# A change to a kernel

A Trainium2 kernel in raw Bass. Each change is traced through the code before it is run; then its result is given, and at the end why.

## The inputs

From the reference program:

~~~python
kernel_name = 'mk_adj_resnorm_d1_adj_r2_fb9445'
_drawn_inputs = setup_inputs
def setup_inputs(seed: int=0):
    np.random.seed(seed)
    _w = jnp.asarray
    def _rec_inputs():
        import jax
        import jax.numpy as jnp
        _gk = jax.random.key(seed)
        x = -9.806e-05 + 1 * jax.random.normal(jax.random.fold_in(_gk, 1), (4096, 64), jnp.float32)
        _w = (1.0 + jnp.arange(4096, dtype=jnp.float32)) ** (-0.5)
        _w = _w / _w.mean()
        _pij = jnp.clip(0.000488281 * _w[:, None] * _w[None, :], 0.0, 1.0)
        _a = jax.random.uniform(jax.random.fold_in(_gk, 2), (4096, 4096)) < _pij
        adj = _a.astype(jnp.int32)
        return (x, adj)
    x, adj = _rec_inputs()
    def _L0_gnn_setup():
        import jax, jax.numpy as jnp
        import numpy as np
        ALPHA = 0.2
        NEG_BIG = -9000000000000000.0
        key = jax.random.key(seed)
        k1, k2, k3, k4, k5 = jax.random.split(key, 5)
        N, M, F_in, F_out = (4096, 4096, 64, 64)
        item_embs = jax.random.normal(k1, (N, F_in), dtype=jnp.float32)
        entity_embs = jax.random.normal(k2, (M, F_in), dtype=jnp.float32)
        adj = jax.random.randint(k3, (N, M), 0, 2, dtype=jnp.int32)
        W = jax.random.normal(k4, (F_in, F_out), dtype=jnp.float32)
        a = jax.random.normal(k5, (2 * F_out, 1), dtype=jnp.float32)
        return {'item_embs': item_embs, 'entity_embs': entity_embs, 'adj': adj, 'W': W, 'a': a}
    _L0_gnn_all = _L0_gnn_setup()
    _L0_gnn_in = {k: v for k, v in _L0_gnn_all.items() if k in ('entity_embs', 'W', 'a')}
    del _L0_gnn_all
    return {'x': x, 'adj': adj, 'L0_gnn_entity_embs': _L0_gnn_in['entity_embs'], 'L0_gnn_W': _L0_gnn_in['W'], 'L0_gnn_a': _L0_gnn_in['a']}
def setup_inputs(seed=0):
    import zlib
    import numpy as np
    out = dict(_drawn_inputs(seed))
    spreads = {}
    factors = {}
    for name, (base, spread) in spreads.items():
        noise = np.random.default_rng([zlib.crc32(name.encode()), seed]).standard_normal(out[name].shape)
        drawn = base * np.exp(spread * noise) if base else spread * noise
        out[name] = jnp.asarray(drawn.astype(out[name].dtype))
    for name, factor in factors.items():
        out[name] = (out[name] * factor).astype(out[name].dtype)
    return out
~~~

## The kernel

This version passes the check below. Parts that the changes do not touch are left out, as marked.

~~~python
import numpy as np
import concourse.bass as bass
from concourse import mybir
from contextlib import ExitStack
P = 128
N, M, F = 4096, 4096, 64
SIZES = (4, 6, 8, 8, 6)
T = max(SIZES)
NG = len(SIZES)
TILE0 = [sum(SIZES[:g]) for g in range(NG)]
NT = N // P
NB = M // P
STEPS = NG * NB
PAIRS = STEPS // 2
GROUP_PAIRS = NB // 2
# ... lines 16 to 30 stand in the diff
Q = 32
QUADS = P // Q
ALPHA = 0.2
CLEAR = 120.0
# ... lines 35 to 49 stand in the diff
    def rows(a, g):
        part = a[P * TILE0[g]:P * (TILE0[g] + SIZES[g]), :]
        return part.rearrange("(p t) m -> p t m", p=P)
    ctx = ExitStack()
    with ctx:
        def sb(name, shape, dt):
            return ctx.enter_context(nc.sbuf_tensor(name, shape, dt))
        def ps(name, shape, dt):
            return ctx.enter_context(nc.psum_tensor(name, shape, dt))
        def sem(name):
            return ctx.enter_context(nc.semaphore(name))
        raw = sb("raw", [P, RAWS, T, P * CHUNK], bf16)
# ... lines 62 to 86 stand in the diff
        qneg = sb("qneg", [P, NB], fp32)
        place = sb("place", [P, NB], fp32)
# ... lines 89 to 98 left out
        pcol = sb("pcol", [P, NT], fp32)
# ... lines 100 to 102 left out
        qmin_neg = sb("qmin_neg", [P, 1], fp32)
        qinv = sb("qinv", [P, 1], fp32)
        qstep = sb("qstep", [P, 1], fp32)
        qbase = sb("qbase", [P, 1], fp32)
        empty = sb("empty", [P, NT], fp32)
# ... lines 108 to 134 stand in the diff
        out_done = sem("out_done")
        ident_done = sem("ident_done")
        iota_done = sem("iota_done")
        stack_done = sem("stack_done")
        const_done = sem("const_done")
        wa_mm = sem("wa_mm")
        wa_done = sem("wa_done")
# ... lines 142 to 147 left out
        qg_mm = sem("qg_mm")
        qg_done = sem("qg_done")
# ... lines 150 to 159 stand in the diff
        p_all_mm = sem("p_all_mm")
        shift_step = sem("shift_step")
# ... lines 162 to 168 stand in the diff
        hist_copied = sem("hist_copied")
        spread_mm = sem("spread_mm")
        st_step = sem("st_step")
        d_done = sem("d_done")
        row_mm = sem("row_mm")
        drow_done = sem("drow_done")
        x_done = sem("x_done")
        z_done = sem("z_done")
        w_done = sem("w_done")
        w_used = sem("w_used")
        acc_free = sem("acc_free")
        turn_sums_mm = sem("turn_sums_mm")
# ... lines 181 to 196 stand in the diff
            return P * SIZES[g]
        def half(g):
            return SIZES[g] // 2
        def fourth(g):
            return -(-SIZES[g] // QUADS)
        def fourths(g):
            return [(k, t, min(fourth(g), SIZES[g] - t)) for k, t in enumerate(range(0, SIZES[g], fourth(g)))]
        def features_at(g, t):
            at = P * (t % half(g)) + F * (t // half(g))
            return slice(at, at + F)
        def made_by(s):
            if s < 0:
# ... lines 209 to 232 stand in the diff
            def load(n):
                g, c = divmod(n, NB // CHUNK)
                if n >= RAWS:
# ... lines 236 to 335 stand in the diff
                part = wts[:, i % SLOTS, 0:cols(g)]
# ... lines 337 to 382 stand in the diff
                    s = NB * g + b
                    for j in range(made_by(s - 1), made_by(s)):
# ... lines 385 to 398 stand in the diff
            e_last = e[:, 0:SIZES[NG - 1], :]
            act.activation(e_last, e_last, ACT.Exp).then_inc(last_elu_done, 1)
        @block.vector
        def _(dve):
            dve.memset(onesf[:, :], 1.0).then_inc(const_done, 1)
            dve.memset(mhalf[:, :], -0.5).then_inc(const_done, 1)
            dve.memset(code_bias[:, :], -FLOOR * LN2).then_inc(const_done, 1)
            dve.memset(ent_sb[:, :, F:FA], 1.0).then_inc(const_done, 1)
            dve.wait_ge(const_done, 1)
            dve.wait_ge(w_in, 16)
# ... lines 409 to 425 stand in the diff
                dve.wait_ge(qcol_step, 2)
                dve.tensor_reduce(qm[:, 0:1], qcol[:, :], AX.X, ALU.max).then_inc(qm_done, 1)
                dve.tensor_scalar(qneg[:, :], qcol[:, :], -1.0, None, ALU.mult).then_inc(qcol_step, 1)
                dve.wait_ge(qcol_step, 3)
                dve.tensor_reduce(qm[:, 1:2], qneg[:, :], AX.X, ALU.max).then_inc(qm_done, 1)
                dve.tensor_scalar(q_bend[:, :], qcol[:, :], ALPHA - 1, None, ALU.mult)
            def q_scale():
# ... lines 433 to 439 stand in the diff
                dve.wait_ge(qg_done, 1)
                dve.tensor_tensor(qabs[:, :], qg[:, 0:1], qg[:, 1:2], ALU.max)
                dve.tensor_tensor(qrange[:, :], qg[:, 0:1], qg[:, 1:2], ALU.add).then_inc(q_step, 1)
                dve.wait_ge(q_step, 1)
                dve.tensor_scalar(margin[:, :], qrange[:, :], 0.01, 1e-6, ALU.mult, ALU.add).then_inc(q_step, 1)
# ... lines 445 to 447 left out
                dve.tensor_tensor(qmin_neg[:, :], qg[:, 1:2], margin[:, :], ALU.add)
                dve.scalar_tensor_tensor(qrange[:, :], margin[:, :], 2.0, qrange[:, :], ALU.mult, ALU.add).then_inc(q_step, 1)
                dve.wait_ge(q_step, 4)
                dve.tensor_scalar(qstep[:, :], qrange[:, :], 1.0 / (CODES * SPAN), None, ALU.mult)
# ... lines 452 to 458 stand in the diff
                dve.wait_ge(q_step, 7)
                dve.wait_ge(iota_done, 1)
                dve.tensor_tensor(offs, place[:, :].unsqueeze(2).to_broadcast([P, NB, CODES]),
                                  steps_k[:, :].unsqueeze(1).to_broadcast([P, NB, CODES]), ALU.subtract).then_inc(offs_done, 1)
                dve.wait_ge(offs_done, 1)
                dve.tensor_scalar(offs, offs, 1.0, None, ALU.min).then_inc(offs_done, 1)
                dve.tensor_scalar(steps_key[:, :], steps_k[:, :], SPAN, None, ALU.mult)
                for c in range(2):
# ... lines 467 to 475 stand in the diff
                dve.tensor_reduce(p_all[0:1, :], misc[0:1, 320:320 + P], AX.X, ALU.max).then_inc(p_all_done, 1)
            def find_shift():
                dve.wait_ge(p_all_mm, 1)
                dve.tensor_scalar(reach[:, :], misc[:, 448:449], qg[:, 0:1], 0.0, ALU.add, ALU.max).then_inc(shift_step, 1)
                dve.tensor_scalar(shift[:, :], qg[:, 0:1], ALPHA, CLEAR, ALU.mult, ALU.add).then_inc(shift_step, 1)
# ... lines 481 to 484 left out
            def decode(g):
# ... lines 486 to 488 left out
                found = misc[:, 0:CODES * m].rearrange("p (t k) -> p t k", k=CODES)
                key_of = lambda a: a[:, 0:m, :]
                dve.wait_ge(spread_mm, g + 1)
# ... lines 492 to 502 stand in the diff
                dve.wait_ge(st_step, n + 4)
                dve.tensor_tensor(st[:, 1, 0:m], st[:, 0, 0:m], pcol[:, s], ALU.add).then_inc(st_step, 1)
                dve.wait_ge(st_step, n + 5)
                dve.tensor_scalar(st[:, 2, 0:m], st[:, 1, 0:m], 0.0, 1 - ALPHA, ALU.max, ALU.mult).then_inc(st_step, 1)
                dve.wait_ge(st_step, n + 6)
                dve.scalar_tensor_tensor(st[:, 2, 0:m], st[:, 0, 0:m], ALPHA, st[:, 2, 0:m], ALU.mult, ALU.add).then_inc(st_step, 1)
                dve.wait_ge(st_step, n + 7)
# ... lines 510 to 653 stand in the diff
            def add_hist(j):
                g, pair = divmod(j, GROUP_PAIRS)
                n = P * half(g)
# ... lines 657 to 663 stand in the diff
                    i = 2 * j + k
                    for c in range(2):
                        to = Q * (2 * c + k)
                        ins = pe.matmul(hist[to:to + Q, 0:n], codes[:, i % NB, :], mask[:, i % RING, n * c:n * c + n],
                                        start=(pair == 0), stop=(pair == GROUP_PAIRS - 1))
                ins.then_inc(hist_mm, 1)
# ... lines 670 to 675 stand in the diff
                    ins = pe.matmul(misc[:, 2 * CODES * r:2 * CODES * r + 2 * CODES], hist_sb[:, P * r:P * r + P],
                                    stack[:, :, :].rearrange("p c k -> p (c k)"), start=True, stop=True)
                ins.then_inc(spread_mm, 1)
            def make_row(g):
                pe.wait_ge(d_done, g + 1)
                for t in range(SIZES[g]):
                    ins = pe.transpose(row_ps[:, P * t:P * t + P], dcol[:, t:t + 1].to_broadcast([P, P]), ident[:, :])
                ins.then_inc(row_mm, 1)
# ... lines 684 to 694 stand in the diff
                    for f in range(2):
                        to = F * k + Q * f
                        pe.matmul(acc[0][to:to + Q, 0:n], ent_sb[:, b, Q * f:Q * f + Q], part[:, n * k:n * k + n],
# ... lines 698 to 715 left out
            def turn_back(g):
                if g + 1 < NG:
                    pe.wait_ge(sums_taken, g + 1)
                else:
                    pe.wait_ge(drow_done, NG)
# ... lines 721 to 752 stand in the diff
            for g in range(NG):
                for b in range(NB):
                    s = NB * g + b
# ... lines 756 to 761 stand in the diff
                        turn_back(g - 1)
                    if g + 1 < NG and b == SPREAD_AT:
                        spread_hist(g + 1)
                    if g + 1 < NG and b == ROW_AT:
# ... lines 766 to 777 left out
    parts = [x[P * a:P * (a + n)].reshape(P, n, F).transpose(2, 1, 0).reshape(F, P * n) for a, n in zip(TILE0, SIZES)]
    xT = np.concatenate(parts, axis=1)
    ent_blocks = ent.reshape(NB, P, F).transpose(1, 0, 2)
    turned_in = np.concatenate([ent.T, xT], axis=0)
# ... lines 782 to 791 left out
~~~

## The check

Each version is built for the chip and then run in the instruction-level simulator with its race detector on. The run must end, and the outputs must be finite and agree with the reference within bounds. A version can fail by a data race, a semaphore race, a deadlock, NaN or inf, wrong values, a read of memory that it has not written, or a refusal by the build. The simulator fills memory that was never written with NaN and refuses most reads of bytes that still belong to an earlier tile.

## Change 1, to the kernel above

~~~diff
--- before.py
+++ after.py
@@ -16,15 +16,14 @@
 CHUNK = 8
 CHUNKS = STEPS // CHUNK
 RAWS = 3
-PIECE = 4
 RING = 40
 SLOTS = 5
-XS = 3
+XS = 4
 LAG = 3
-PARTS = 6
 CODES = 32
 SPAN = 128.0
 FLOOR = 100.0
+LIFT = 40.0
 LN2 = 0.6931471805599453
 SUM_BLOCKS = 7
 FA = F + 1
@@ -35,15 +34,16 @@
 EPS = 1e-5
 ACC_AT = 3
 TURN_SUMS_AT = 6
-SUMS_AT = 7
 TURN_BACK_AT = 10
-FEATS_AT = 11
-ELU_AT = 14
+ELU_AT = 15
 HIST_COPY_AT = 27
 SPREAD_AT = 29
 DECODE_AT = 28
 ROW_AT = 31
-DROW_AT = 30
+DROW_AT = 31
+P_ROWS_AT = range(2, 23, 3)
+SUMS_AT = 23
+SUMS_TAKEN_AT = 27
 def attention_layernorm(nc, x, adj, ent_blocks, turned_in, weights_in, out):
     fp32, bf16, i32 = mybir.dt.float32, mybir.dt.bfloat16, mybir.dt.int32
     ALU, ACT, AX = mybir.AluOpType, mybir.ActivationFunctionType, mybir.AxisListType
@@ -62,25 +62,21 @@
         mask = sb("mask", [P, RING, P * T], bf16)
         pb = sb("pb", [P, N], fp32)
         ent_sb = sb("ent_sb", [P, NB, FA], fp32)
-        x_sb = sb("x_sb", [P, T, F], fp32)
+        x_sb = sb("x_sb", [P, NT, F], fp32)
         wts = sb("wts", [P, SLOTS, P * T], fp32)
         xm = sb("xm", [P, XS, P * T], bf16)
         drow = sb("drow", [P, 2, P * T], bf16)
         codes = sb("codes", [P, NB, CODES], bf16)
         ident = sb("ident", [P, P], bf16)
         w_sb = sb("w_sb", [F, 2 * F + 2], fp32)
-        a_rep = sb("a_rep", [F, 2, P], fp32)
-        p_rep = sb("p_rep", [P, P], fp32)
-        wa2_row = sb("wa2_row", [P, F], fp32)
+        wa_row = sb("wa_row", [P, 2, F], fp32)
         onesf = sb("onesf", [P, P], fp32)
         identf = sb("identf", [P, P], fp32)
         stack = sb("stack", [P, 2, CODES], fp32)
         steps_k = sb("steps_k", [P, CODES], fp32)
         steps_key = sb("steps_key", [P, CODES], fp32)
         code_bias = sb("code_bias", [P, 1], fp32)
-        hist_sb = sb("hist_sb", [P, P * T // 2], fp32)
         above = sb("above", [P, T, CODES], fp32)
-        keys = sb("keys", [P, T, CODES], fp32)
         acc_sb = sb("acc_sb", [P, P * T // 2], fp32)
         wsum_sb = sb("wsum_sb", [P, 2 * P], fp32)
         qcol = sb("qcol", [P, NB], fp32)
@@ -108,27 +104,24 @@
         st = sb("st", [P, 4, T], fp32)
         dcol = sb("dcol", [P, T], bf16)
         ent_sum = sb("ent_sum", [P, FA], fp32)
-        h = sb("h", [P, T, FA], fp32)
         e = sb("e", [P, T, F], fp32)
         y = sb("y", [P, T, F], fp32)
         total = sb("total", [P, T], fp32)
-        minus1 = sb("minus1", [P, T], fp32)
         mean = sb("mean", [P, T], fp32)
         var = sb("var", [P, T], fp32)
         rstd = sb("rstd", [P, T], fp32)
         mhalf = sb("mhalf", [P, T], fp32)
-        y_out = sb("y_out", [P, T, F], fp32)
         ent_wa2 = wts[:, 0:2, :].rearrange("p s (b f) -> p (s b) f", f=F)
         offs = wts[:, 2, 0:NB * CODES].rearrange("p (b k) -> p b k", k=CODES)
-        turned = mask[F:2 * F, RING - 8:RING, :].rearrange("p s n -> p (s n)").bitcast(fp32)
+        a_rep = wts[0:F, 4, 0:2 * P].rearrange("f (k m) -> f k m", k=2)
+        hist_sb = acc_sb
+        x_wa1 = mask[:, RING - 8:RING - 4, :].rearrange("p s n -> p (s n)").bitcast(fp32).rearrange("p (t f) -> p t f", f=F)
         pairs = [ps(f"pairs{i}", [P, 2, P * T], bf16) for i in range(2)]
         acc = [ps(f"acc{i}", [P, 512], fp32) for i in range(2)]
         hist = ps("hist", [P, 512], fp32)
         misc = ps("misc", [P, 512], fp32)
         row_ps = misc[:, :].bitcast(bf16)
-        p_bank = [acc[0], acc[1], hist]
         w_in = sem("w_in")
-        x_turned_in = [sem(f"x_turned_in{k}") for k in range(2)]
         ent_in = sem("ent_in")
         adj_in = [sem(f"adj_in{i}") for i in range(RAWS)]
         x_in = sem("x_in")
@@ -150,10 +143,9 @@
         q_step = sem("q_step")
         offs_done = sem("offs_done")
         codes_done = sem("codes_done")
+        pcol_step = sem("pcol_step")
         p_mm = sem("p_mm")
         p_rows = sem("p_rows")
-        pcol_mm = sem("pcol_mm")
-        pcol_done = sem("pcol_done")
         p_top_done = sem("p_top_done")
         p_top_mm = sem("p_top_mm")
         p_all_done = sem("p_all_done")
@@ -162,7 +154,6 @@
         bias_done = sem("bias_done")
         sum_mm = sem("sum_mm")
         sum_done = sem("sum_done")
-        clamp_done = sem("clamp_done")
         pair_mm = sem("pair_mm")
         mask_done = sem("mask_done")
         hist_mm = sem("hist_mm")
@@ -181,16 +172,15 @@
         sums_taken = sem("sums_taken")
         turn_back_mm = sem("turn_back_mm")
         feats_taken = sem("feats_taken")
-        ep_step = sem("ep_step")
+        fin_step = sem("fin_step")
         att_done = sem("att_done")
-        elu_step = sem("elu_step")
         elu_done = sem("elu_done")
+        var_done = sem("var_done")
+        rstd_done = sem("rstd_done")
         y_done = sem("y_done")
         last_step = sem("last_step")
         last_att_done = sem("last_att_done")
         last_elu_done = sem("last_elu_done")
-        last_var_done = sem("last_var_done")
-        last_rstd_done = sem("last_rstd_done")
         last_done = sem("last_done")
         block = ctx.enter_context(nc.Block())
         def cols(g):
@@ -209,24 +199,18 @@
                 return GROUP_PAIRS
             first = NB - (RING - NB)
             return min(PAIRS, (s + RING) // 2 if s >= first else GROUP_PAIRS + GROUP_PAIRS * s // first)
-        def pieces_of(pair):
-            return 2 * pair // PIECE + 1
         @block.sync
         def _(sp):
             sp.dma_start(w_sb[:, :], weights_in).then_inc(w_in, 16)
             sp.dma_start(ent_sb[:, :, 0:F], ent_blocks).then_inc(ent_in, 16)
-            for k in range(2):
-                part = slice(N // 2 * k, N // 2 * (k + 1))
-                sp.dma_start(turned[:, part], turned_in[F:2 * F, part]).then_inc(x_turned_in[k], 16)
-            sp.dma_start(x_sb[:, 0:SIZES[0], :], rows(x, 0)).then_inc(x_in, 16)
+            for g in range(NG):
+                sp.dma_start(x_sb[:, TILE0[g]:TILE0[g] + SIZES[g], :], rows(x, g)).then_inc(x_in, 16)
             for g in range(NG):
                 if g < NG - 1:
                     sp.wait_ge(y_done, g + 1)
                 else:
                     sp.wait_ge(last_done, 1)
-                sp.dma_start(rows(out, g), y_out[:, 0:SIZES[g], :]).then_inc(out_done, 16)
-                if g + 1 < NG:
-                    sp.dma_start(x_sb[:, 0:SIZES[g + 1], :], rows(x, g + 1)).then_inc(x_in, 16)
+                sp.dma_start(rows(out, g), y[:, 0:SIZES[g], :]).then_inc(out_done, 16)
             sp.wait_ge(out_done, 16 * NG)
         @block.gpsimd
         def _(pool):
@@ -236,100 +220,50 @@
                     pool.wait_ge(pair_mm, (n - RAWS + 1) * CHUNK // 2)
                 pool.dma_start(raw[:, n % RAWS, 0:SIZES[g], :],
                                rows(adj, g)[:, :, P * CHUNK * c:P * CHUNK * (c + 1)]).then_inc(adj_in[n % RAWS], 16)
-            chained = [0]
-            def chain(ins):
-                chained[0] += 1
-                ins.then_inc(ep_step, 1)
-                pool.wait_ge(ep_step, chained[0])
-            def add_up(to_sum, src, n):
-                width = F // 2
-                while width:
-                    to = e[:, 0:n, 0:width] if width > 1 else to_sum[:, 0:n].unsqueeze(2)
-                    chain(pool.tensor_tensor(to, src[:, 0:n, 0:width], src[:, 0:n, width:2 * width], ALU.add))
-                    src, width = e, width // 2
-            def finish(g, part):
+            def deviation(g):
                 n = SIZES[g]
-                y_g, e_g, x_gr = y[:, 0:n, :], e[:, 0:n, :], x_sb[:, 0:n, :]
-                small = lambda a: a[:, 0:n]
-                spread = lambda a: a[:, 0:n].unsqueeze(2).to_broadcast([P, n, F])
-                if part == 0:
-                    h_g, none = h[:, 0:n, 0:F], empty[:, TILE0[g]:TILE0[g] + n]
-                    pool.wait_ge(d_done, g + 1)
-                    pool.wait_ge(sum_done, 1)
-                    chain(pool.tensor_tensor(e_g, ent_sum[:, 0:F].unsqueeze(1).to_broadcast([P, n, F]),
-                                             none.unsqueeze(2).to_broadcast([P, n, F]), ALU.mult))
-                    chain(pool.tensor_scalar(small(total), none, float(M), 0.0, ALU.mult, ALU.add))
-                    pool.wait_ge(sums_taken, g + 1)
-                    chain(pool.tensor_tensor(small(total).unsqueeze(2), small(total).unsqueeze(2), h[:, 0:n, F:FA], ALU.add))
-                    chain(pool.tensor_tensor(small(total), small(total), small(minus1), ALU.pow))
-                    pool.wait_ge(feats_taken, g + 1)
-                    chain(pool.tensor_tensor(h_g, h_g, e_g, ALU.add))
-                    pool.wait_ge(x_in, 16 * (g + 1))
-                    chain(pool.tensor_tensor(y_g, h_g, spread(total), ALU.mult))
-                    pool.tensor_tensor(y_g, y_g, x_gr, ALU.add).then_inc(att_done, 1)
-                elif part == 1:
-                    pool.wait_ge(elu_done, g + 1)
-                    chain(pool.tensor_tensor(y_g, y_g, e_g, ALU.add))
-                    chain(pool.tensor_tensor(y_g, y_g, x_gr, ALU.add))
-                elif part == 2:
-                    add_up(mean, y, n)
-                    chain(pool.tensor_scalar(small(mean), small(mean), 1.0 / F, 0.0, ALU.mult, ALU.add))
-                elif part == 3:
-                    chain(pool.tensor_tensor(y_g, y_g, spread(mean), ALU.subtract))
-                    chain(pool.tensor_tensor(e_g, y_g, y_g, ALU.mult))
-                elif part == 4:
-                    add_up(var, e, n)
-                    chain(pool.tensor_scalar(small(var), small(var), 1.0 / F, EPS, ALU.mult, ALU.add))
-                    chain(pool.tensor_tensor(small(rstd), small(var), small(mhalf), ALU.pow))
-                else:
-                    if g >= 1:
-                        pool.wait_ge(out_done, 16 * g)
-                    pool.tensor_tensor(y_out[:, 0:n, :], y_g, spread(rstd), ALU.mult).then_inc(y_done, 1)
+                pool.wait_ge(var_done, g + 1)
+                pool.tensor_tensor(rstd[:, 0:n], var[:, 0:n], mhalf[:, 0:n], ALU.pow).then_inc(rstd_done, 1)
             pool.wait_ge(w_in, 16)
             load(0)
             pool.iota(steps_k[:, :], [[1, CODES]], base=0, channel_multiplier=0,
                       allow_small_or_imprecise_dtypes=True).then_inc(iota_done, 1)
             pool.memset(ident[:, :], 0.0).then_inc(ident_done, 1)
             pool.memset(identf[:, :], 0.0).then_inc(ident_done, 1)
-            pool.memset(minus1[:, :], -1.0).then_inc(ident_done, 1)
-            pool.wait_ge(ident_done, 3)
+            pool.wait_ge(ident_done, 2)
             pool.affine_select(out=identf[:, :], in_=identf[:, :], compare_op=ALU.not_equal, fill=1.0,
                                base=0, pattern=[[-1, P]], channel_multiplier=1).then_inc(ident_done, 1)
             pool.affine_select(out=ident[:, :], in_=ident[:, :], compare_op=ALU.not_equal, fill=1.0,
                                base=0, pattern=[[-1, P]], channel_multiplier=1).then_inc(ident_done, 1)
             for n in range(1, RAWS):
                 load(n)
-            parts = []
-            for g in range(NG - 1):
-                first = (g + 1) * (NB // CHUNK) + (RING - NB) // CHUNK + RAWS + 4
-                parts += [(first + part // 2, g, part) for part in range(PARTS)]
             for n in range(RAWS, CHUNKS):
                 load(n)
-                while parts and parts[0][0] <= n:
-                    finish(*parts.pop(0)[1:])
-            for _, g, part in parts:
-                finish(g, part)
-            n = SIZES[NG - 1]
-            pool.wait_ge(last_var_done, 1)
-            pool.tensor_tensor(rstd[:, 0:n], var[:, 0:n], mhalf[:, 0:n], ALU.pow).then_inc(last_rstd_done, 1)
+                g, k = divmod(n - RAWS - (RING + 24) // CHUNK, NB // CHUNK)
+                if k == 2 and 0 <= g < NG - 2:
+                    deviation(g)
+            for g in range(NG - 2, NG):
+                deviation(g)
         @block.scalar
         def _(act):
             act.wait_ge(const_done, 2)
             act.activation(rstd[:, :], mhalf[:, :], ACT.Exp)
             def p_row(c):
                 act.wait_ge(p_mm, c + 1)
-                act.activation(pb[:, 512 * c:512 * c + 512], p_bank[c % 3][:, :], ACT.Copy,
-                               scale=1 - ALPHA).then_inc(p_rows, 1)
+                act.activation(pb[:, 512 * c:512 * c + 512], misc[:, :], ACT.Copy, scale=1 - ALPHA).then_inc(p_rows, 1)
             def store_pair(j):
                 i = 2 * j
                 act.wait_ge(pair_mm, j + 1)
                 if i >= RING:
-                    act.wait_ge(x_done, i + 2 - RING)
+                    act.wait_ge(x_done, (i - RING) // 2 + 1)
                 n = cols(i // NB)
-                act.activation(mask[:, i % RING:i % RING + 2, 0:n], pairs[j % 2][:, :, 0:n], ACT.Copy).then_inc(mask_done, 1)
+                act.activation(mask[:, i % RING:i % RING + 2, 0:n], pairs[j % 2][:, :, 0:n], ACT.Relu,
+                               scale=2.0 ** LIFT).then_inc(mask_done, 1)
             def copy_hist(g):
                 n = P * half(g)
                 act.wait_ge(hist_mm, GROUP_PAIRS * (g + 1))
+                if g >= 2:
+                    act.wait_ge(turn_back_mm, g - 1)
                 act.activation(hist_sb[:, 0:n], hist[:, 0:n], ACT.Copy).then_inc(hist_copied, 1)
             def weights(g, b):
                 i = NB * g + b
@@ -337,46 +271,33 @@
                 act.wait_ge(z_done, i + 1)
                 act.activation(part, part, ACT.Exp, bias=q_bias[:, b:b + 1]).then_inc(w_done, 1)
             def elu(g):
-                y_g, e_g = y[:, 0:SIZES[g], :], e[:, 0:SIZES[g], :]
+                e_g = e[:, 0:SIZES[g], :]
                 act.wait_ge(att_done, g + 1)
-                act.activation(e_g, y_g, ACT.Relu, scale=-1.0).then_inc(elu_step, 1)
-                act.wait_ge(elu_step, 2 * g + 1)
-                act.activation(e_g, e_g, ACT.Exp, scale=-1.0).then_inc(elu_step, 1)
-                act.activation(y_g, y_g, ACT.Relu)
-                act.wait_ge(elu_step, 2 * g + 2)
-                act.activation(e_g, e_g, ACT.Copy, bias=-1.0).then_inc(elu_done, 1)
+                act.activation(e_g, e_g, ACT.Exp).then_inc(elu_done, 1)
+            def take_row(g):
+                act.wait_ge(row_mm, g + 1)
+                if g >= 2:
+                    act.wait_ge(x_done, GROUP_PAIRS * (g - 1))
+                act.activation(drow[:, g % 2, 0:cols(g)], row_ps[:, 0:cols(g)], ACT.Copy).then_inc(drow_done, 1)
             def take_acc(g):
                 act.wait_ge(w_used, NB * (g + 1))
                 if g:
                     act.wait_ge(turn_back_mm, g)
+                act.wait_ge(spread_mm, min(g + 2, NG))
                 rows_of_sums = Q * len(fourths(g))
                 act.activation(acc_sb[:, 0:P * half(g)], acc[0][:, 0:P * half(g)], ACT.Copy)
                 act.activation(wsum_sb[0:rows_of_sums, 0:P * fourth(g)], acc[1][0:rows_of_sums, 0:P * fourth(g)],
                                ACT.Copy).then_inc(acc_free, 1)
-            def take_sums(g):
-                act.wait_ge(turn_sums_mm, g + 1)
-                if g:
-                    act.wait_ge(y_done, g)
-                for k, t, n in fourths(g):
-                    ins = act.activation(h[:, t:t + n, F:FA],
-                                         misc[:, 0:QUADS * n].rearrange("p (c k) -> p c k", k=QUADS)[:, :, k:k + 1], ACT.Copy)
-                ins.then_inc(sums_taken, 1)
-            def take_feats(g):
-                act.wait_ge(turn_back_mm, g + 1)
-                m = half(g)
-                for k in range(2):
-                    ins = act.activation(h[:, m * k:m * k + m, 0:F],
-                                         misc[:, 0:P * m].rearrange("p (t f) -> p t f", f=P)[:, :, F * k:F * k + F], ACT.Copy)
-                ins.then_inc(feats_taken, 1)
-            for c in range(8):
-                p_row(c)
-            for j in range(2):
+            for j in range(4):
                 store_pair(j)
             act.wait_ge(offs_done, 2)
             act.activation(codes[:, :, :], offs, ACT.Exp, bias=code_bias[:, :], scale=SPAN * LN2).then_inc(codes_done, 1)
-            for j in range(2, GROUP_PAIRS):
+            for j in range(4, GROUP_PAIRS):
                 store_pair(j)
+                if j == 10:
+                    p_row(0)
             copy_hist(0)
+            take_row(0)
             act.wait_ge(bias_done, 1)
             for g in range(NG):
                 for b in range(NB):
@@ -385,14 +306,14 @@
                         store_pair(j)
                     if g and b == ACC_AT:
                         take_acc(g - 1)
-                    if g and b == SUMS_AT:
-                        take_sums(g - 1)
-                    if g and b == FEATS_AT:
-                        take_feats(g - 1)
+                    if g == 0 and b in P_ROWS_AT:
+                        p_row(1 + P_ROWS_AT.index(b))
                     if g and b == ELU_AT:
                         elu(g - 1)
                     if g + 1 < NG and b == HIST_COPY_AT:
                         copy_hist(g + 1)
+                    if g + 1 < NG and b == DROW_AT:
+                        take_row(g + 1)
                     weights(g, b)
             take_acc(NG - 1)
             act.wait_ge(last_att_done, 1)
@@ -409,17 +330,11 @@
             dve.tensor_tensor(a_rep[:, :, :], onesf[0:F, :].unsqueeze(1).to_broadcast([F, 2, P]),
                               w_sb[:, 2 * F:2 * F + 2].unsqueeze(2).to_broadcast([F, 2, P]), ALU.mult).then_inc(rep_done, 1)
             dve.wait_ge(wa_mm, 1)
-            dve.tensor_copy(p_rep[F:2 * F, :], acc[0][F:2 * F, 0:P]).then_inc(wa_done, 1)
-            dve.tensor_copy(wa2_row[:, :], acc[0][:, 2 * P:2 * P + F]).then_inc(wa_done, 1)
-            dve.wait_ge(wa_done, 2)
-            def clamp(k):
-                n, part = divmod(k, CHUNK // PIECE)
-                dve.wait_ge(adj_in[n % RAWS], 16 * (n // RAWS + 1))
-                piece = raw[:, n % RAWS, 0:SIZES[n // (NB // CHUNK)], P * PIECE * part:P * PIECE * (part + 1)]
-                dve.tensor_scalar(piece, piece, 1.0, 0.0, ALU.min, ALU.max).then_inc(clamp_done, 1)
+            dve.tensor_copy(wa_row[:, :, :], acc[0][:, 0:2 * F].rearrange("p (k f) -> p k f", f=F)).then_inc(wa_done, 1)
+            dve.wait_ge(wa_done, 1)
             def q_columns():
                 dve.wait_ge(ent_in, 16)
-                dve.tensor_tensor(ent_wa2[:, :, :], ent_sb[:, :, 0:F], wa2_row[:, :].unsqueeze(1).to_broadcast([P, NB, F]),
+                dve.tensor_tensor(ent_wa2[:, :, :], ent_sb[:, :, 0:F], wa_row[:, 1, :].unsqueeze(1).to_broadcast([P, NB, F]),
                                   ALU.mult).then_inc(qcol_step, 1)
                 dve.wait_ge(qcol_step, 1)
                 dve.tensor_reduce(qcol[:, :], ent_wa2[:, :, :], AX.X, ALU.add).then_inc(qcol_step, 1)
@@ -433,7 +348,7 @@
                 dve.wait_ge(qm_mm, 1)
                 dve.tensor_reduce(q_two[:, :], misc[0:2, 0:P], AX.X, ALU.max).then_inc(q_two_done, 1)
                 dve.wait_ge(q_two_done, 1)
-                dve.wait_ge(ident_done, 4)
+                dve.wait_ge(ident_done, 3)
                 dve.tensor_scalar(q_diag[:, :], identf[0:2, 0:2], q_two[:, :], None, ALU.mult).then_inc(q_diag_done, 1)
                 dve.wait_ge(qg_mm, 1)
                 dve.tensor_copy(qg[:, :], misc[:, P:P + 2]).then_inc(qg_done, 1)
@@ -452,7 +367,7 @@
                 dve.tensor_scalar(qrange[:, :], qrange[:, :], 1.0 / CODES, None, ALU.mult).then_inc(q_step, 1)
                 dve.wait_ge(q_step, 5)
                 dve.reciprocal(qinv[:, :], qrange[:, :])
-                dve.scalar_tensor_tensor(qbase[:, :], qstep[:, :], FLOOR - 127.0, qmin_neg[:, :], ALU.mult,
+                dve.scalar_tensor_tensor(qbase[:, :], qstep[:, :], FLOOR - LIFT - 127.0, qmin_neg[:, :], ALU.mult,
                                          ALU.subtract).then_inc(q_step, 1)
                 dve.wait_ge(q_step, 6)
                 dve.tensor_scalar(place[:, :], qcol[:, :], qmin_neg[:, :], qinv[:, :], ALU.add, ALU.mult).then_inc(q_step, 1)
@@ -467,9 +382,12 @@
                     dve.tensor_tensor(stack[:, c, :], identf[:, 2 * Q * c:2 * Q * c + Q], identf[:, 2 * Q * c + Q:2 * Q * c + 2 * Q],
                                       ALU.add).then_inc(stack_done, 1)
             def p_columns():
-                dve.wait_ge(pcol_mm, 1)
-                dve.tensor_copy(pcol[:, :], misc[:, 256:256 + NT]).then_inc(pcol_done, 1)
-                dve.wait_ge(pcol_done, 1)
+                dve.wait_ge(x_in, 16 * NG)
+                dve.tensor_tensor(x_wa1[:, :, :], x_sb[:, :, :], wa_row[:, 0, :].unsqueeze(1).to_broadcast([P, NT, F]),
+                                  ALU.mult).then_inc(pcol_step, 1)
+                dve.wait_ge(pcol_step, 1)
+                dve.tensor_reduce(pcol[:, :], x_wa1[:, :, :], AX.X, ALU.add).then_inc(pcol_step, 1)
+                dve.wait_ge(pcol_step, 2)
                 dve.tensor_reduce(p_top[:, :], pcol[:, :], AX.X, ALU.max).then_inc(p_top_done, 1)
             def p_highest():
                 dve.wait_ge(p_top_mm, 1)
@@ -492,11 +410,11 @@
                 dve.scalar_tensor_tensor(key_of(above), found, 0.0, steps_key[:, :].unsqueeze(1).to_broadcast([P, m, CODES]),
                                          ALU.is_gt, ALU.mult).then_inc(st_step, 1)
                 dve.wait_ge(st_step, n + 1)
-                dve.scalar_tensor_tensor(key_of(keys), found.bitcast(i32), 2.0 ** -23, key_of(above), ALU.mult,
+                dve.scalar_tensor_tensor(key_of(above), found.bitcast(i32), 2.0 ** -23, key_of(above), ALU.mult,
                                          ALU.add).then_inc(st_step, 1)
                 dve.wait_ge(st_step, n + 2)
                 dve.tensor_reduce(st[:, 3, 0:m].rearrange("p (c r) -> p r c", c=2),
-                                  key_of(keys).rearrange("p (r c) k -> p r c k", c=2), AX.X, ALU.max).then_inc(st_step, 1)
+                                  key_of(above).rearrange("p (r c) k -> p r c k", c=2), AX.X, ALU.max).then_inc(st_step, 1)
                 dve.wait_ge(st_step, n + 3)
                 dve.tensor_scalar(empty[:, s], st[:, 3, 0:m], 1.0, None, ALU.is_le)
                 dve.tensor_scalar(st[:, 0, 0:m], st[:, 3, 0:m], qstep[:, :], qbase[:, :], ALU.mult, ALU.add).then_inc(st_step, 1)
@@ -510,144 +428,164 @@
                 if g:
                     dve.wait_ge(row_mm, g)
                 dve.tensor_scalar(dcol[:, 0:m], st[:, 2, 0:m], -1.0, shift[:, :], ALU.mult, ALU.add).then_inc(d_done, 1)
-            def take_row(g):
-                dve.wait_ge(row_mm, g + 1)
-                if g >= 2:
-                    dve.wait_ge(x_done, NB * (g - 1))
-                dve.tensor_copy(drow[:, g % 2, 0:cols(g)], row_ps[:, 0:cols(g)]).then_inc(drow_done, 1)
-            def masked(i):
+            def masked(j):
+                i = 2 * j
                 g, n = i // NB, cols(i // NB)
-                dve.wait_ge(mask_done, i // 2 + 1)
+                dve.wait_ge(mask_done, j + 1)
                 dve.wait_ge(drow_done, g + 1)
                 if i >= XS:
-                    dve.wait_ge(z_done, i - XS + 1)
-                dve.tensor_tensor(xm[:, i % XS, 0:n], mask[:, i % RING, 0:n], drow[:, g % 2, 0:n], ALU.mult).then_inc(x_done, 1)
+                    dve.wait_ge(z_done, i - XS + 2)
+                dve.tensor_tensor(xm[:, i % XS:i % XS + 2, 0:n], mask[:, i % RING:i % RING + 2, 0:n],
+                                  drow[:, g % 2, 0:n].unsqueeze(1).to_broadcast([P, 2, n]), ALU.min).then_inc(x_done, 1)
             def exponents(g, b):
                 i, n = NB * g + b, cols(g)
                 if i >= SLOTS:
                     dve.wait_ge(w_used, i - SLOTS + 1)
-                dve.wait_ge(x_done, i + 1)
+                dve.wait_ge(x_done, i // 2 + 1)
                 dve.scalar_tensor_tensor(wts[:, i % SLOTS, 0:n], pb[:, P * TILE0[g]:P * TILE0[g] + n], q_bend[:, b:b + 1],
                                          xm[:, i % XS, 0:n], ALU.max, ALU.add).then_inc(z_done, 1)
-            def finish_last():
-                g, n = NG - 1, SIZES[NG - 1]
-                y_g, e_g, x_gr = y[:, 0:n, :], e[:, 0:n, :], x_sb[:, 0:n, :]
+            fin = [0]
+            def fin_wait():
+                dve.wait_ge(fin_step, fin[0])
+            def fin_inc(ins):
+                fin[0] += 1
+                ins.then_inc(fin_step, 1)
+            def totals(g, sums):
+                k, c, n = len(fourths(g)), fourth(g), SIZES[g]
+                order = lambda a: a.rearrange("p (k c) -> p k c", c=c)
+                dve.wait_ge(turn_sums_mm, g + 1)
+                ins = dve.scalar_tensor_tensor(order(total[:, 0:n]), order(empty[:, TILE0[g]:TILE0[g] + n]), float(M),
+                                               sums[:, 0:QUADS * c].rearrange("p (c k) -> p k c", k=QUADS)[:, 0:k, :],
+                                               ALU.mult, ALU.add)
+                ins.then_inc(sums_taken, 1)
+                dve.wait_ge(sums_taken, g + 1)
+                fin_inc(dve.reciprocal(total[:, 0:n], total[:, 0:n]))
+            def features(g):
+                dve.wait_ge(turn_back_mm, g + 1)
+                dve.wait_ge(sum_done, 1)
+                if g:
+                    dve.wait_ge(out_done, 16 * g)
+                for t in range(SIZES[g]):
+                    row = TILE0[g] + t
+                    ins = dve.scalar_tensor_tensor(y[:, t, :], ent_sum[:, 0:F], empty[:, row:row + 1],
+                                                   misc[:, features_at(g, t)], ALU.mult, ALU.add)
+                ins.then_inc(feats_taken, 1)
+                dve.wait_ge(feats_taken, g + 1)
+            def finish(g, part):
+                n = SIZES[g]
+                y_g, e_g, x_gr = y[:, 0:n, :], e[:, 0:n, :], x_sb[:, TILE0[g]:TILE0[g] + n, :]
                 spread = lambda a: a[:, 0:n].unsqueeze(2).to_broadcast([P, n, F])
-                chained = [0]
-                def chain(ins):
-                    chained[0] += 1
-                    ins.then_inc(last_step, 1)
-                    dve.wait_ge(last_step, chained[0])
-                dve.wait_ge(y_done, g)
-                dve.wait_ge(turn_sums_mm, g + 1)
-                for k, t0, m in fourths(g):
-                    for c in range(m):
-                        t, row, at = t0 + c, TILE0[g] + t0 + c, QUADS * c + k
-                        dve.scalar_tensor_tensor(h[:, t, F:FA], ent_sum[:, F:FA], empty[:, row:row + 1],
-                                                 hist[:, at:at + 1], ALU.mult, ALU.add)
-                dve.wait_ge(turn_back_mm, g + 1)
-                for t in range(n):
-                    row = TILE0[g] + t
-                    ins = dve.scalar_tensor_tensor(h[:, t, 0:F], ent_sum[:, 0:F], empty[:, row:row + 1],
-                                                   misc[:, features_at(g, t)], ALU.mult, ALU.add)
-                chain(ins)
-                chain(dve.reciprocal(total[:, 0:n], h[:, 0:n, F]))
-                dve.wait_ge(x_in, 16 * (g + 1))
-                chain(dve.tensor_tensor(y_g, h[:, 0:n, 0:F], spread(total), ALU.mult))
-                chain(dve.tensor_tensor(y_g, y_g, x_gr, ALU.add))
-                dve.tensor_scalar(e_g, y_g, 0.0, None, ALU.min).then_inc(last_att_done, 1)
-                chain(dve.scalar_tensor_tensor(y_g, y_g, 0.0, x_gr, ALU.max, ALU.add))
-                dve.wait_ge(last_elu_done, 1)
-                chain(dve.scalar_tensor_tensor(y_g, e_g, -1.0, y_g, ALU.add, ALU.add))
-                chain(dve.tensor_reduce(mean[:, 0:n], y_g, AX.X, ALU.add))
-                chain(dve.scalar_tensor_tensor(y_g, spread(mean), -1.0 / F, y_g, ALU.mult, ALU.add))
-                chain(dve.tensor_tensor(e_g, y_g, y_g, ALU.mult))
-                chain(dve.tensor_reduce(var[:, 0:n], e_g, AX.X, ALU.add))
-                dve.tensor_scalar(var[:, 0:n], var[:, 0:n], 1.0 / F, EPS, ALU.mult, ALU.add).then_inc(last_var_done, 1)
-                dve.wait_ge(last_rstd_done, 1)
-                dve.wait_ge(out_done, 16 * g)
-                dve.tensor_tensor(y_out[:, 0:n, :], y_g, spread(rstd), ALU.mult).then_inc(last_done, 1)
+                if part == 0:
+                    totals(g, misc if g + 1 < NG else hist)
+                elif part == 1:
+                    features(g)
+                elif part == 2:
+                    fin_wait()
+                    fin_inc(dve.tensor_tensor(y_g, y_g, spread(total), ALU.mult))
+                elif part == 3:
+                    fin_wait()
+                    fin_inc(dve.tensor_tensor(y_g, y_g, x_gr, ALU.add))
+                elif part == 4:
+                    fin_wait()
+                    dve.tensor_scalar(e_g, y_g, 0.0, None, ALU.min).then_inc(att_done, 1)
+                    fin_inc(dve.scalar_tensor_tensor(y_g, y_g, 0.0, x_gr, ALU.max, ALU.add))
+                elif part == 5:
+                    fin_wait()
+                    dve.wait_ge(elu_done, g + 1)
+                    fin_inc(dve.scalar_tensor_tensor(y_g, e_g, -1.0, y_g, ALU.add, ALU.add))
+                elif part == 6:
+                    fin_wait()
+                    fin_inc(dve.tensor_reduce(mean[:, 0:n], y_g, AX.X, ALU.add))
+                elif part == 7:
+                    fin_wait()
+                    fin_inc(dve.scalar_tensor_tensor(y_g, spread(mean), -1.0 / F, y_g, ALU.mult, ALU.add))
+                elif part == 8:
+                    fin_wait()
+                    fin_inc(dve.tensor_tensor(e_g, y_g, y_g, ALU.mult))
+                elif part == 9:
+                    fin_wait()
+                    fin_inc(dve.tensor_reduce(var[:, 0:n], e_g, AX.X, ALU.add))
+                elif part == 10:
+                    fin_wait()
+                    dve.tensor_scalar(var[:, 0:n], var[:, 0:n], 1.0 / F, EPS, ALU.mult, ALU.add).then_inc(var_done, 1)
+                else:
+                    dve.wait_ge(rstd_done, g + 1)
+                    dve.tensor_tensor(y_g, y_g, spread(rstd), ALU.mult).then_inc(
+                        y_done if g + 1 < NG else last_done, 1)
             q_columns()
             q_scale()
-            clamped = [0]
-            def clamp_to(pair):
-                while clamped[0] < min(pieces_of(pair), STEPS // PIECE):
-                    clamp(clamped[0])
-                    clamped[0] += 1
-            clamp_to(3)
             p_columns()
-            clamp_to(5)
             p_highest()
-            clamp_to(7)
             find_shift()
-            dve.wait_ge(sum_mm, 1)
-            dve.tensor_reduce(ent_sum[:, :], acc[1][:, 0:FA * SUM_BLOCKS].rearrange("p (b f) -> p f b", f=FA),
-                              AX.X, ALU.add).then_inc(sum_done, 1)
-            clamp_to(GROUP_PAIRS - 1)
             decode(0)
-            take_row(0)
-            dve.wait_ge(p_rows, 8)
+            dve.wait_ge(p_rows, 1)
             masked(0)
+            fin_at = {7: 0, 11: 1, 12: 2, 13: 3, 14: 4, 17: 5, 18: 6, 19: 7, 20: 8, 21: 9, 22: 10, 25: 11}
             for g in range(NG):
                 for b in range(NB):
                     s = NB * g + b
-                    clamp_to(made_by(s + 2))
+                    if g == 0 and b == SUMS_TAKEN_AT:
+                        dve.wait_ge(sum_mm, 1)
+                        dve.tensor_reduce(ent_sum[:, :], misc[:, 0:FA * SUM_BLOCKS].rearrange("p (b f) -> p f b", f=FA),
+                                          AX.X, ALU.add).then_inc(sum_done, 1)
+                    if g and b in fin_at:
+                        finish(g - 1, fin_at[b])
                     if g + 1 < NG and b == DECODE_AT:
                         decode(g + 1)
-                    if g + 1 < NG and b == DROW_AT:
-                        take_row(g + 1)
-                    if s + 1 < STEPS:
-                        masked(s + 1)
+                    if b % 2 and s + 1 < STEPS:
+                        if b == NB - 1:
+                            dve.wait_ge(p_rows, 8)
+                        masked(s // 2 + 1)
                     exponents(g, b)
-            finish_last()
+            for part in range(12):
+                finish(NG - 1, part)
         @block.tensor
         def _(pe):
             pe.wait_ge(w_in, 16)
             pe.wait_ge(rep_done, 1)
-            pe.matmul(acc[0][:, 0:2 * P], w_sb[:, 0:2 * F], a_rep[:, :, :].rearrange("f k m -> f (k m)"),
-                      start=True, stop=True)
-            pe.matmul(acc[0][:, 2 * P:2 * P + F], a_rep[:, 1, :], w_sb[:, 0:F], start=True, stop=True).then_inc(wa_mm, 1)
-            def p_row(c):
-                if c % 4 == 0:
-                    pe.wait_ge(x_turned_in[c // 4], 16)
-                if c >= 3:
-                    pe.wait_ge(p_rows, c - 2)
-                pe.matmul(p_bank[c % 3][:, :], p_rep[F:2 * F, :], turned[:, 512 * c:512 * c + 512],
-                          start=True, stop=True).then_inc(p_mm, 1)
+            for k in range(2):
+                ins = pe.matmul(acc[0][:, F * k:F * k + F], a_rep[:, k, :], w_sb[:, 0:F], start=True, stop=True)
+            ins.then_inc(wa_mm, 1)
             def q_highest():
                 pe.wait_ge(qm_done, 2)
-                pe.wait_ge(ident_done, 4)
+                pe.wait_ge(ident_done, 3)
                 pe.matmul(misc[0:2, 0:P], qm[:, :], identf[:, :], start=True, stop=True).then_inc(qm_mm, 1)
             def q_to_all():
                 pe.wait_ge(q_diag_done, 1)
                 pe.matmul(misc[:, P:P + 2], onesf[0:2, :], q_diag[:, :], start=True, stop=True).then_inc(qg_mm, 1)
-            def p_columns():
-                for t in range(NT):
-                    ins = pe.matmul(misc[:, 256 + t:257 + t], turned[:, P * t:P * t + P], p_rep[F:2 * F, 0:1],
-                                    start=True, stop=True)
-                ins.then_inc(pcol_mm, 1)
+            def p_row(c):
+                pe.wait_ge(pcol_step, 2)
+                if c == 1:
+                    pe.wait_ge(drow_done, 1)
+                if c:
+                    pe.wait_ge(p_rows, c)
+                for t in range(4):
+                    ins = pe.transpose(misc[:, P * t:P * t + P], pcol[:, 4 * c + t:4 * c + t + 1].to_broadcast([P, P]), identf[:, :])
+                ins.then_inc(p_mm, 1)
             def p_highest():
                 pe.wait_ge(p_top_done, 1)
                 pe.matmul(misc[0:1, 320:320 + P], p_top[:, :], identf[:, :], start=True, stop=True).then_inc(p_top_mm, 1)
             def p_to_all():
                 pe.wait_ge(p_all_done, 1)
                 pe.matmul(misc[:, 448:449], onesf[0:1, :], p_all[0:1, :], start=True, stop=True).then_inc(p_all_mm, 1)
-            def entity_sums():
-                pe.wait_ge(p_rows, 8)
-                pe.wait_ge(ent_in, 16)
-                pe.wait_ge(const_done, 4)
-                for b in range(0, NB, SUM_BLOCKS):
-                    k = min(SUM_BLOCKS, NB - b)
-                    ins = pe.matmul(acc[1][:, 0:FA * k], onesf[:, :], ent_sb[:, b:b + k, :].rearrange("p b f -> p (b f)"),
-                                    start=(b == 0), stop=(b + k >= NB))
-                ins.then_inc(sum_mm, 1)
+            def entity_sums(k):
+                b = SUM_BLOCKS * k
+                n = min(SUM_BLOCKS, NB - b)
+                if k == 0:
+                    pe.wait_ge(p_rows, 8)
+                    pe.wait_ge(const_done, 4)
+                ins = pe.matmul(misc[:, 0:FA * n], onesf[:, :], ent_sb[:, b:b + n, :].rearrange("p b f -> p (b f)"),
+                                start=(b == 0), stop=(b + n >= NB))
+                if b + n >= NB:
+                    ins.then_inc(sum_mm, 1)
             def turn_pair(j):
-                pe.wait_ge(clamp_done, pieces_of(j))
+                n = 2 * j // CHUNK
+                pe.wait_ge(adj_in[n % RAWS], 16 * (n // RAWS + 1))
                 if j >= 2:
                     pe.wait_ge(mask_done, j - 1)
                 for k in range(2):
                     i = 2 * j + k
-                    n, at = i // CHUNK, P * (i % CHUNK)
+                    at = P * (i % CHUNK)
                     for t in range(SIZES[i // NB]):
                         ins = pe.transpose(pairs[j % 2][:, k, P * t:P * t + P], raw[:, n % RAWS, t, at:at + P], ident[:, :])
                 ins.then_inc(pair_mm, 1)
@@ -657,7 +595,6 @@
                 pe.wait_ge(mask_done, j + 1)
                 if j == 0:
                     pe.wait_ge(codes_done, 1)
-                    pe.wait_ge(p_rows, 8)
                 if g and pair == 0:
                     pe.wait_ge(hist_copied, g)
                 for k in range(2):
@@ -670,6 +607,11 @@
             def spread_hist(g):
                 pe.wait_ge(hist_copied, g + 1)
                 pe.wait_ge(stack_done, 2)
+                if g == 0:
+                    pe.wait_ge(shift_step, 3)
+                    pe.wait_ge(p_rows, 1)
+                if g == 1:
+                    pe.wait_ge(sum_done, 1)
                 if g >= 2:
                     pe.wait_ge(feats_taken, g - 1)
                 for r in range(half(g)):
@@ -684,11 +626,8 @@
             def weigh(g, b):
                 i = NB * g + b
                 pe.wait_ge(w_done, i + 1)
-                if b == 0:
-                    if g:
-                        pe.wait_ge(acc_free, g)
-                    else:
-                        pe.wait_ge(sum_done, 1)
+                if b == 0 and g:
+                    pe.wait_ge(acc_free, g)
                 part = wts[:, i % SLOTS, :]
                 n = P * half(g)
                 for k in range(2):
@@ -721,32 +660,24 @@
                 for t in range(half(g)):
                     ins = pe.transpose(misc[:, P * t:P * t + P], acc_sb[:, P * t:P * t + P], identf[:, :])
                 ins.then_inc(turn_back_mm, 1)
-            pe.wait_ge(wa_done, 2)
-            for c in range(5):
-                p_row(c)
             q_highest()
-            for c in range(5, 7):
-                p_row(c)
             q_to_all()
-            p_row(7)
-            pe.wait_ge(ident_done, 5)
-            for j in range(4):
-                turn_pair(j)
-            p_columns()
+            pe.wait_ge(ident_done, 4)
             hists = [0]
             def hist_to(pair):
                 while hists[0] < pair:
                     add_hist(hists[0])
                     hists[0] += 1
-            for j in range(4, GROUP_PAIRS):
+            for j in range(GROUP_PAIRS):
                 turn_pair(j)
                 if j == 5:
                     p_highest()
                 if j == 7:
                     p_to_all()
-                if j == 6:
-                    entity_sums()
-                hist_to(j - 1)
+                if j == 9:
+                    p_row(0)
+                if j >= 4:
+                    hist_to(j - 1)
             hist_to(GROUP_PAIRS)
             spread_hist(0)
             make_row(0)
@@ -756,6 +687,10 @@
                     for j in range(made_by(s - 1), made_by(s)):
                         turn_pair(j)
                     hist_to(made_by(s - 2))
+                    if g == 0 and b in P_ROWS_AT:
+                        p_row(1 + P_ROWS_AT.index(b))
+                    if g == 0 and 0 <= b - SUMS_AT < -(-NB // SUM_BLOCKS):
+                        entity_sums(b - SUMS_AT)
                     if g and b == TURN_SUMS_AT:
                         turn_sums(g - 1)
                     if g and b == TURN_BACK_AT:
~~~

### Trace

1. Hunks in order.
- Constants: `XS` 3 to 4, `LIFT = 40.0` added, `PIECE` and `PARTS` gone, new positions `P_ROWS_AT`, `SUMS_AT`, `SUMS_TAKEN_AT`, `DROW_AT = 31`.
- SBUF: `x_sb` holds all NT tiles. `wa_row` replaces `wa2_row` and `p_rep`. `a_rep` aliases `wts` slot 4, `hist_sb` is `acc_sb`, `x_wa1` aliases `mask` slots 32 to 35. `keys`, `h`, `y_out`, `turned` and `p_bank` go.
- Semaphores: `pcol_step`, `fin_step`, `var_done` and `rstd_done` are new; `clamp_done`, `pcol_mm` and others go.
- SP: all x loads come first, and output comes from `y`.
- Pool: only loads and `deviation`.
- ACT: `Relu` with scale 2^40, `p_row` reads `misc`, `take_row` arrives, sums and features leave.
- DVE: clamps go, `masked` works on pairs with `min`, and `finish` runs in 12 parts.
- PE: `p_row` is four transposes into `misc`, entity sums go into `misc`, `spread_hist` gets extra waits.

2. Setup aliases. `a_rep` is slot 4, 256 fp32 on 64 partitions. PE reads it before `wa_mm`, and DVE waits for `wa_mm` before anything later, so the first exponent write to slot 4 is ordered. `wa_row` comes from `acc[0][:, 0:2 * F]`. The second `start=True` clears bits, not data, by the Trainium skill's PSUM page, so the k=0 half survives. `x_wa1` takes 4·1024 bf16 = 2048 fp32 = 32·64. ACT first stores slots 32 and up (pair 16) after `act.wait_ge(bias_done, 1)`, which follows the p columns. Closed.

3. Does dropping the clamp change values? `adj` is 0 or 1. The mask becomes 0 or 2^40, exact in bf16. `min(mask, drow)` gives 0 or d when d is nonnegative, and `shift` includes `CLEAR` = 120. Histogram sums rise by 2^40: at most about 2^28·2^40·2^12 = 2^80, finite. The key is log2 plus 127, so the base must lose `LIFT`; `FLOOR - LIFT - 127.0` does that. The in-place `above` reads and writes the same elements after a `st_step` wait. Closed.

4. Pair slots. `masked(j)` has i = 2j and writes xm slots i%4 and i%4+1. At j=2 it waits z_done 2, so exponents 0 and 1 are done. At s=31 pair 16 has i=32 and waits z_done 30, and 31 are already issued. At s=157 pair 79 has i=158 and waits 156. For `mask`, `store_pair(20)` (i=40) waits x_done 1, and pair 0 read slots 0 and 1. For `drow`, group 2 waits x_done 16, all of group 0. Closed.

5. Pb layout. `x_sb[p, TILE0[g]+t]` uses `rows(x, g)`, as `raw` does, so transposing `pcol` column 4c+t to `misc` columns P*t gives `pb` the same order as the mask columns. Group 0 needs four tiles, one `p_row`. `range(2, 23, 3)` is 2,5,8,11,14,17,20, seven positions, making eight. DVE waits `p_rows` 8 before group 1. Closed.

6. Early tenants of bank `misc`, in PE issue order:
- `q_highest` writes columns 0 to 127 and `q_to_all` writes 128 and 129.
- At j=5 `p_highest` writes `misc[0:1, 320:448]`.
- At j=7 `p_to_all` writes `misc[:, 448:449]`, then increments `p_all_mm`.
- At j=9 `p_row(0)` transposes into `misc[:, P * t:P * t + P]` for t=0 to 3, columns 0 to 511.

The readers of what is written before `p_row(0)` are on DVE. `qg` is copied before `offs_done` and `pcol_step`, so `p_row(0)` is ordered behind it. The row at 320 is read before `p_all_done`, which `p_to_all` waits for. Column 448 is read in `find_shift`: after `dve.wait_ge(p_all_mm, 1)`, `dve.tensor_scalar(reach[:, :], misc[:, 448:449], ...)` increments `shift_step`.

7. Does anything hold `p_row(0)` until the `reach` read has finished? Its waits are `pe.wait_ge(pcol_step, 2)`; for c=1 `drow_done`; for c>0 `p_rows`. At c=0 only `pcol_step` 2 remains. Both increments come in `p_columns`, before `p_highest` and `find_shift`, so this wait says nothing about `reach`.

8. Could a wait between j=7 and j=9 carry the order indirectly?
- `turn_pair(8)` and `turn_pair(9)` wait `adj_in` and `mask_done` 7 and 8.
- `adj_in` comes from pool loads, which wait on `pair_mm`.
- `mask_done` comes from ACT, whose `store_pair(7)` waits only `pair_mm` while i<40. ACT's single earlier DVE wait is `offs_done` 2, before `p_columns`.
- `add_hist` 6, 7 and 8 wait `mask_done`. `codes_done` is for j=0 only and follows `offs_done`. `hist_copied` needs g>0.

No path leads from `shift_step` to `p_row(0)`. The first PE wait on it is `pe.wait_ge(shift_step, 3)` in `spread_hist(0)`, issued after the whole j loop. That guard comes after the overwrite it would have to prevent.

9. What the old code did: its `p_row` wrote `acc` and `hist` banks, and its `p_columns` wrote columns 256 to 287 before `p_highest`. Column 448 was not overwritten before the spread. The new transposes create the overlap: t=3 covers columns 384 to 511, all 128 partitions. It is a PE write against a DVE read, same bank, same quadrants, same bytes, unordered. The skill's PSUM page demands a semaphore for two engines on one bank and quadrant. The time gap of roughly two turned pairs may keep the value right in practice, but the order is not established.

10. Remaining misc use. `p_row(1)` waits `drow_done` 1, so ACT has read `row_ps`. Entity sums wait `p_rows` 8, and five trips at b=23 to 27 end before DVE's read at b=27. `spread_hist(1)` waits `sum_done`. These close.

11. Shared `acc_sb`. `copy_hist(1)` at b=27 precedes `take_acc(0)`, which waits `spread_mm` 2. `copy_hist(2)` waits `turn_back_mm` 1. The last `take_acc(4)` waits `min(6, 5)` = 5. Closed.

12. Epilogue. `features(g)` waits `out_done` 16·g before rewriting `y`. Chained parts wait `fin_step`. `deviation(0)` follows load 13 and needs `var_done` at s=54; load 14 serves pair 56, turned around s=72. No cycle appears. Growth is mainly `x_sb`, +6 KiB, against removed buffers including `h` and `y_out`.

13. Forecast. Numbers and slot counts hold. The one fault met is the unordered pair `reach` read of `misc[:, 448:449]` and `p_row(0)` write over it, early in the run and present in the dependency graph on every schedule. A data race report is expected; a small chance remains that the accesses are too far apart in time to be flagged.

Verdict before the run: it fails with a data race (chance of passing: 20 in 100).

### Result

The version failed with a data race.

~~~text
PsumBankConflict: PSUM bank conflict (core 0): PE WRITE(misc) and the earlier DVE READ(misc) both use PSUM bank 7, partitions 0-31, and nothing orders them: the earlier instruction is DVE instruction #36 and engine PE is only synchronized with DVE instructions through #35.
Prior Instruction I-815 : DVE TensorScalarPtr wait:S[p_all_mm]>=1 out=[dt.float32@reach_set:[[1, 128], [1, 1]]] in=[dt.float32@misc_set+448:[[512, 128], [1, 1]], dt.float32@qg_set:[[2, 128], [1, 1]], 0] op0=AluOpType.add reverse0=False op1=AluOpType.max reverse1=False apply_transpose=False is_tensor_scalar_addr=False is_scalar_tensor_tensor=False is_tensor_tensor_scan=False negate_second_output=False  update:S[shift_step]++1
Current Instruction I-2042 :  PE Matmult wait:S[pcol_step]>=2 out=[dt.float32@misc_set:[[512, 128], [1, 128]]] in=[dt.float32@identf_set:[[128, 128], [1, 128]], dt.float32@pcol_set:[[32, 128], [0, 128]]] start_tensor_calc=True stop_tensor_calc=True is_transpose=True tile_size=(128, 128) tile_position=(0, 0) 
~~~

## Trying a fix

Step 7 found this: I-815 is the `reach` read, I-2042 the first `p_row(0)` transpose, in PSUM bank 7. `shift_step` must gate c=0. Printed waits would then starve: `last_att_done` is never incremented, and `deviation(2)` needs n=21 but `CHUNKS` is 20.

~~~diff
--- before.py
+++ after.py
@@ -241,7 +241,7 @@
                 load(n)
                 g, k = divmod(n - RAWS - (RING + 24) // CHUNK, NB // CHUNK)
-                if k == 2 and 0 <= g < NG - 2:
+                if k == 2 and 0 <= g < NG - 3:
                     deviation(g)
-            for g in range(NG - 2, NG):
+            for g in range(NG - 3, NG):
                 deviation(g)
         @block.scalar
@@ -317,7 +317,5 @@
                     weights(g, b)
             take_acc(NG - 1)
-            act.wait_ge(last_att_done, 1)
-            e_last = e[:, 0:SIZES[NG - 1], :]
-            act.activation(e_last, e_last, ACT.Exp).then_inc(last_elu_done, 1)
+            elu(NG - 1)
         @block.vector
         def _(dve):
@@ -556,4 +554,6 @@
             def p_row(c):
                 pe.wait_ge(pcol_step, 2)
+                if c == 0:
+                    pe.wait_ge(shift_step, 3)
                 if c == 1:
                     pe.wait_ge(drow_done, 1)
~~~

`find_shift` needs only `p_all_mm`, issued at j=7, so the wait at j=9 adds no printed cycle; the third `shift_step` increment likely stands in left-out lines, as `spread_hist(0)` already needs it. `elu(NG - 1)` supplies the fifth `elu_done`, and Pool now makes all five `rstd_done`, the last three after every load. The remaining risk is a fault in left-out lines such as `turn_sums`, or in numbers the race hid. Chance of passing: 77 in 100.

The patched version passed the check.

The run confirms that the three hunks together pass, but neither deadlock hunk was tested alone; none ran on a chip. The new wait cures the race. `shift_step` 1 would already cover `reach`; 3 orders more than that read needs. The third increment is in no printed line; since the run ended, it must stand in lines that are left out. The unused `last_step`, `last_att_done` and `last_elu_done` could go.

## Why change 1 failed

The rule, in the message and in the Trainium skill's PSUM page: two engines' accesses to one bank and quadrant must be ordered, here by a semaphore wait. Before the change `p_bank` kept the p rows out of `misc`. The deadlocks' rule: a wait needs as many increments as it counts. That page makes a chip collision an error with wrong reads, so on a chip `reach` can be wrong when the two accesses meet, or when the t=3 transpose lands before the read; no version was run on a chip.

The trace in hindsight. The forecast was right; steps 6 to 8 decided it. Step 12's "No cycle appears" misses starved waits in two places. ACT ends on `last_att_done`, which the new `finish` never increments, while DVE needs `elu_done` 5 and gets four. Before that, k == 2 with g >= 0 occurs only at n = 13 and 17, so DVE would stall at `rstd_done` 3. By the code both hang; the race ended the run first, and the patched version mends both. Step 13's "The one fault met" leaves both out. Step 8's "`add_hist` 6, 7 and 8" is false: only 0 to 6 precede `p_row(0)`, and 7 follows it. Its "single earlier DVE wait" is false: ACT also waits `const_done` 2. Its "pool loads, which wait on `pair_mm`" holds only from load 3 on: pairs 8 and 9 read load 2, which has no such wait. Step 1's "only loads and `deviation`" leaves out the constants that Pool still builds. None of these slips alters the race. The result settles the doubt whether the gap in time hides it.

To carry over. When a producer moves into a PSUM bank shared with small scratch results, list every access that another engine makes to that bank in the same quadrants, whichever columns it touches, and find a wait or a chain of waits that orders each one. When `finish` code is merged into shared parts, recount each semaphore's increments for every group, the last included.
